# A change to a kernel

A Trainium2 kernel in Tile for eight cores. Each change is traced through the code before it is run; then its result is given, and at the end why.

## The inputs

From the reference program:

~~~python
kernel_name = 'mk_adj_seq_d1_adj_r2_a7f8b7'
~~~

The reference program's inputs, by name, type and shape, before any split over the cores:

~~~text
x: bfloat16 [8, 1024, 256]
adj: bfloat16 [8, 1024, 1024]
L0_gnn_Wq: bfloat16 [256, 256]
L0_gnn_bq: bfloat16 [256]
L0_gnn_Wk: bfloat16 [256, 256]
L0_gnn_bk: bfloat16 [256]
L0_gnn_Wv: bfloat16 [256, 256]
L0_gnn_bv: bfloat16 [256]
L0_gnn_Wo: bfloat16 [256, 256]
L0_gnn_bo: bfloat16 [256]
L0_gnn_gamma: bfloat16 [256]
L0_gnn_beta: bfloat16 [256]
~~~

## The kernel

This version passes the check below.

~~~python
import math
import concourse.bass as bass
from concourse import mybir
from concourse.libnrt import ArmIdentity, PhysicalAddress, get_dma_mask_from_physical
from concourse.masks import make_identity
BF = mybir.dt.bfloat16
F32 = mybir.dt.float32
AF = mybir.ActivationFunctionType
OP = mybir.AluOpType
N, D, H, DK = 1024, 256, 8, 32
NT = N // 128
CH = [(0, 2), (2, 2), (4, 2), (6, 1), (7, 1)]
SCALE = 1.0 / math.sqrt(DK)
LOGICAL = [ArmIdentity(k, n=128).logical for k in range(128)]
def input_shard_spec():
    b = ("core_a", "core_b", "hbm")
    return {"x": (b, None, None), "adj": (b, None, None)}
def kernel(tc, ins, outs):
    nc = tc.nc
    x, adj, out = ins["x"][:, :, :], ins["adj"][:, :, :], outs[0][:, :, :]
    W = {k: ins["L0_gnn_W" + k][:, :] for k in "qkvo"}
    B = {k: ins["L0_gnn_b" + k][:] for k in "qkvo"}
    with (
        tc.tile_pool(name="const", bufs=1) as cp,
        tc.tile_pool(name="work", bufs=6) as wp,
        tc.tile_pool(name="small", bufs=4) as sp,
        tc.tile_pool(name="ps_s", bufs=3, space=bass.MemoryType.PSUM) as ps_s,
        tc.tile_pool(name="ps_o", bufs=1, space=bass.MemoryType.PSUM) as ps_o,
        tc.tile_pool(name="ps_m", bufs=1, space=bass.MemoryType.PSUM) as ps_m,
    ):
        ident = cp.tile([128, 128], BF, name="ident")
        make_identity(nc, ident[:])
        xr = x[0].rearrange("(p t) d -> p t d", t=NT)
        ar = adj[0].rearrange("(p t) k -> p t k", t=NT)
        xs = [cp.tile([128, 2, D], BF, name=f"xs{i}") for i in range(4)]
        wn = {k: cp.tile([128, 2, D], BF, name=f"wn_{k}") for k in "qkvo"}
        adjn = [cp.tile([128, nt, N], BF, name=f"adjn{c}") for c, (_, nt) in enumerate(CH)]
        bqk = cp.tile([4, 128], BF, name="bqk")
        bv2 = cp.tile([2, 128], BF, name="bv2")
        bo = cp.tile([1, D], BF, name="bo")
        gb = cp.tile([128, 2, D], BF, name="gb")
        def load_x(eng, i):
            eng.dma_start(xs[i][:], xr[:, 2 * i : 2 * i + 2, :])
        def load_w(eng, k):
            eng.dma_start(wn[k][:], W[k].rearrange("(a p) d -> p a d", p=128))
        def load_adj(eng, c):
            t0, nt = CH[c]
            eng.dma_start(adjn[c][:], ar[:, t0 : t0 + nt, :])
        load_x(nc.sync, 0)
        load_w(nc.scalar, "k")
        load_w(nc.sync, "q")
        nc.scalar.dma_start(bqk[0:2, :], B["q"].rearrange("(g p) -> g p", p=128))
        nc.scalar.dma_start(bqk[2:4, :], B["k"].rearrange("(g p) -> g p", p=128))
        load_x(nc.sync, 1)
        load_x(nc.sync, 2)
        load_x(nc.sync, 3)
        load_w(nc.sync, "v")
        load_adj(nc.sync, 0)
        load_adj(nc.sync, 1)
        load_w(nc.sync, "o")
        nc.sync.dma_start(bv2[:], B["v"].rearrange("(g p) -> g p", p=128))
        nc.sync.dma_start(bo[:], B["o"].unsqueeze(0))
        nc.sync.dma_start(gb[:, 0, :], ins["L0_gnn_gamma"][:].unsqueeze(0).to_broadcast([128, D]))
        nc.sync.dma_start(gb[:, 1, :], ins["L0_gnn_beta"][:].unsqueeze(0).to_broadcast([128, D]))
        for c in range(2, len(CH)):
            load_adj(nc.sync, c)
        one = cp.tile([128, 128], BF, name="one")
        nc.vector.memset(one[:], 1.0)
        mhalf = cp.tile([128, 2], F32, name="mhalf")
        nc.vector.memset(mhalf[:], -0.5)
        warm = sp.tile([128, 1], F32, name="warm")
        nc.scalar.activation(warm[:], mhalf[:, 0:1], AF.Exp)
        wT = {k: cp.tile([128, 2, D], BF, name=f"wT_{k}") for k in "qkvo"}
        xT = cp.tile([128, 2, N], BF, name="xT")
        qT = cp.tile([128, 2, N], BF, name="qT")
        kT = cp.tile([128, 2, N], BF, name="kT")
        v_sb = cp.tile([128, NT, H, DK + 1], BF, name="v_sb")
        nc.vector.memset(v_sb[:, :, :, DK : DK + 1], 1.0)
        adjT = [cp.tile([128, NT, nt, 128], BF, name=f"adjT{c}") for c, (_, nt) in enumerate(CH)]
        bT = cp.tile([128, 4], F32, name="bT")
        bvT = cp.tile([128, 2], BF, name="bvT")
        brow = cp.tile([1, D], BF, name="brow")
        onat = [cp.tile([128, nt, 2, 128], BF, name=f"onat{c}") for c, (_, nt) in enumerate(CH)]
        oT = [cp.tile([128, 2, nt * 128], BF, name=f"oT{c}") for c, (_, nt) in enumerate(CH)]
        ysb = [cp.tile([128, nt, D], BF, name=f"ysb{c}") for c, (_, nt) in enumerate(CH)]
        recv = [cp.tile([128, 8, nt * D], BF, name=f"recv{c}") for c, (_, nt) in enumerate(CH)]
        outv = out.rearrange("r (p t) d -> p r t d", t=NT)
        S_, V_ = nc.scalar, nc.vector
        LAST = len(CH) - 1
        fins = {}
        def ps(pool, shape, dt):
            if pool == "s":
                return ps_s.tile(shape, dt, name="s_ps", tag="s")
            if pool == "o":
                return ps_o.tile(shape, dt, name="o_ps", tag="o")
            return ps_m.tile(shape, dt, name="m_ps", tag="m")
        def evict(eng, dst, src, bias=None):
            if eng is nc.scalar:
                if bias is None:
                    nc.scalar.copy(dst, src)
                else:
                    nc.scalar.activation(dst, src, AF.Identity, bias=bias)
            elif bias is None:
                nc.vector.tensor_copy(dst, src)
            else:
                nc.vector.tensor_scalar(dst, src, bias, None, op0=OP.add)
        def w_mm(pt, k, gs):
            for a in range(2):
                for n, g in enumerate(gs):
                    nc.tensor.transpose(
                        pt[:, a, n * 128 : (n + 1) * 128], wn[k][:, g, a * 128 : (a + 1) * 128], ident[:]
                    )
        def x_mm(pt, i):
            for a in range(2):
                for j in range(2):
                    nc.tensor.transpose(
                        pt[:, a, j * 128 : (j + 1) * 128], xs[i][:, j, a * 128 : (a + 1) * 128], ident[:]
                    )
        def proj_mm(pp, k, g, i):
            for a in range(2):
                nc.tensor.matmul(
                    pp, wT[k][:, a, g * 128 : (g + 1) * 128], xT[:, a, i * 256 : (i + 1) * 256], start=(a == 0), stop=(a == 1)
                )
        def w_step(k, pool="m"):
            pt = ps(pool, [128, 2, 256], BF)
            w_mm(pt, k, [0, 1])
            return lambda: evict(V_, wT[k][:], pt[:])
        def wkq1_step():
            pt = ps("m", [128, 2, 2, 128], BF)
            w_mm(pt[:, 0], "k", [1])
            w_mm(pt[:, 1], "q", [1])
            def ev():
                evict(V_, wT["k"][:, :, 128:256], pt[:, 0])
                evict(V_, wT["q"][:, :, 128:256], pt[:, 1])
            return ev
        def p_step(k, g, pairs, pool="m"):
            pp = ps(pool, [128, len(pairs) * 256], F32)
            for n, i in enumerate(pairs):
                proj_mm(pp[:, n * 256 : (n + 1) * 256], k, g, i)
            dst = (kT if k == "k" else qT)[:, g, pairs[0] * 256 : (pairs[-1] + 1) * 256]
            col = (2 if k == "k" else 0) + g
            return lambda: evict(V_, dst, pp[:], bias=bT[:, col : col + 1])
        def v_step(i, pool="m"):
            pp = ps(pool, [128, 2, D], F32)
            for j in range(2):
                for a in range(2):
                    nc.tensor.matmul(
                        pp[:, j, :], xT[:, a, (2 * i + j) * 128 : (2 * i + j + 1) * 128], wT["v"][:, a, :],
                        start=(a == 0), stop=(a == 1),
                    )
            return lambda: evict(
                V_, v_sb[:, 2 * i : 2 * i + 2, :, 0:DK], pp[:].rearrange("p t (h d) -> p t h d", h=H)
            )
        def brow_step():
            pt = ps("m", [128, 2], BF)
            nc.tensor.transpose(pt[:], bv2[:], ident[0:2, 0:2])
            nc.vector.tensor_copy(bvT[:], pt[:])
            pb = ps("m", [1, D], F32)
            for a in range(2):
                nc.tensor.matmul(pb[:], bvT[:, a : a + 1], wT["o"][:, a, :], start=(a == 0), stop=False)
            nc.tensor.matmul(pb[:], one[0:1, 0:1], bo[:], start=False, stop=True)
            return lambda: evict(V_, brow[:], pb[:])
        def adj_step(c, hf, pool="m"):
            nt = CH[c][1]
            nj = 8 // nt
            pt = ps(pool, [128, nj, nt, 128], BF)
            src = adjn[c][:].rearrange("p t (k j) -> p t j k", j=NT)
            for j in range(nj):
                for t in range(nt):
                    nc.tensor.transpose(pt[:, j, t, :], src[:, t, hf * nj + j, :], ident[:])
            return lambda: nc.vector.tensor_scalar(
                adjT[c][:, hf * nj : hf * nj + nj, :, :], pt[:], 1e-8, None, op0=OP.max
            )
        def o_step(c, gs):
            nt = CH[c][1]
            pt = ps("m", [128, len(gs), nt, 128], BF)
            for n, g in enumerate(gs):
                for t in range(nt):
                    nc.tensor.transpose(pt[:, n, t, :], onat[c][:, t, g, :], ident[:])
            return lambda: evict(
                V_, oT[c][:, gs[0] : gs[-1] + 1, :], pt[:].rearrange("p g t q -> p g (t q)")
            )
        def y_step(c):
            t0, nt = CH[c]
            py = ps("m", [128, nt, D], F32)
            for t in range(nt):
                tt = t0 + t
                nc.tensor.matmul(py[:, t, :], ident[:], xs[tt // 2][:, tt % 2, :], start=True, stop=False)
                nc.tensor.matmul(py[:, t, :], one[0:1, 0:128], brow[:], start=False, stop=False)
                for g in range(2):
                    nc.tensor.matmul(
                        py[:, t, :], oT[c][:, g, t * 128 : (t + 1) * 128], wT["o"][:, g, :],
                        start=False, stop=(g == 1),
                    )
            def ev():
                st = sp.tile([128, nt, 6], F32, name="st")
                mv = sp.tile([128, nt, 2], F32, name="mv")
                rs = sp.tile([128, nt], F32, name="rs")
                z = sp.tile([128, nt, D], F32, name="z")
                for t in range(nt):
                    nc.vector.bn_stats(st[:, t, :], py[:, t, :])
                for t in range(nt):
                    nc.vector.bn_aggr(mv[:, t, :], st[:, t, :])
                nc.vector.tensor_scalar(rs[:], mv[:, :, 1], 1e-5, None, op0=OP.add)
                nc.gpsimd.tensor_tensor(rs[:], rs[:], mhalf[:, 0:nt], op=OP.pow)
                for t in range(nt):
                    nc.vector.scalar_tensor_tensor(
                        z[:, t, :], py[:, t, :], mv[:, t, 0:1], gb[:, 0, :], op0=OP.subtract, op1=OP.mult
                    )
                def fin():
                    for t in range(nt):
                        nc.vector.scalar_tensor_tensor(
                            ysb[c][:, t, :], z[:, t, :], rs[:, t : t + 1], gb[:, 1, :], op0=OP.mult, op1=OP.add
                        )
                fins[c] = fin
            return ev
        with tc.collective(
            replica_groups=[list(range(8))], shared_outs=[r[:] for r in recv], sems=len(CH)
        ) as cc:
            def exchange(c):
                t0, nt = CH[c]
                for arm in tc.SwitchCoreId([mybir.EngineType.Pool, mybir.EngineType.SP], n=128):
                    me = arm.logical % 8
                    base = int(arm) // 8 * 8
                    zero = next(PhysicalAddress.from_phys(k) for k in range(base, base + 8) if LOGICAL[k] % 8 == 0)
                    if me:
                        cc.remote_dma(
                            recv[c][:, me, :],
                            ysb[c][:].rearrange("p t d -> p (t d)"),
                            remote_sem=cc.sems[c],
                            pid=zero.pnc,
                            routing_id=zero.rid,
                            dma_engine_mask=get_dma_mask_from_physical(arm.pa.phys, zero.phys),
                        )
                    else:
                        total = sum(
                            bin(get_dma_mask_from_physical(k, zero.phys)).count("1")
                            for k in range(base, base + 8)
                            if k != zero.phys
                        )
                        if c == 0:
                            cc.wait_entry_barrier(synchronizes=[recv[0][:]])
                        cc.wait_inc(cc.sems[c], total, acquire=[recv[c][:]])
                        nc.sync.dma_start(outv[:, 0, t0 : t0 + nt, :], ysb[c][:])
                        nc.sync.dma_start(
                            outv[:, 1:8, t0 : t0 + nt, :],
                            recv[c][:, 1:8, :].rearrange("p r (t d) -> p r t d", t=nt),
                        )
            bats = []
            for c, (t0, nt) in enumerate(CH):
                for g in range(2):
                    nb = 2 * nt
                    bats += [(c, g, i, nb) for i in range(nb)]
            n = len(bats)
            sps, pes, pms, ops = {}, {}, {}, {}
            def score(b):
                c, g, i, nb = bats[b]
                t0, nt = CH[c]
                nk = NT // nb
                s = [ps("s", [128, 2, nk, nt * 128], F32) for _ in range(2)]
                for k2 in range(nk):
                    kt = i * nk + k2
                    for h in range(4):
                        r = h * DK
                        nc.tensor.matmul(
                            s[h // 2][:, h % 2, k2, :],
                            kT[r : r + DK, g, kt * 128 : (kt + 1) * 128],
                            qT[r : r + DK, g, t0 * 128 : (t0 + nt) * 128],
                            start=True,
                            stop=True,
                        )
                sps[b] = s
            def soft(b):
                pes[b] = wp.tile([128, 4, 512], BF, name="pe")
                s = sps.pop(b)
                for pr in range(2):
                    nc.scalar.activation(
                        pes[b][:, 2 * pr : 2 * pr + 2, :],
                        s[pr][:].rearrange("p h k q -> p h (k q)"),
                        AF.Exp,
                        scale=SCALE,
                    )
            def mask(b, eng, lo, hi):
                c, g, i, nb = bats[b]
                nt = CH[c][1]
                nk = NT // nb
                if b not in pms:
                    pms[b] = wp.tile([128, 4, nk, nt * 128], BF, name="pm")
                eng.tensor_tensor(
                    pms[b][:, lo:hi].rearrange("p h k q -> p h (k q)"),
                    pes[b][:, lo:hi, :],
                    adjT[c][:, i * nk : (i + 1) * nk, :, :]
                    .rearrange("p k t q -> p (k t q)")
                    .unsqueeze(1)
                    .to_broadcast([128, hi - lo, 512]),
                    op=OP.mult,
                )
            def pv(b):
                c, g, i, nb = bats[b]
                nt = CH[c][1]
                nk = NT // nb
                if i == 0:
                    ops[c, g] = ps("o", [128, nt, 4, DK + 1], F32)
                o, pm = ops[c, g], pms[b]
                for h in range(4):
                    for k2 in range(nk):
                        kt = i * nk + k2
                        for t in range(nt):
                            nc.tensor.matmul(
                                o[:, t, h, :],
                                pm[:, h, k2, t * 128 : (t + 1) * 128],
                                v_sb[:, kt, g * 4 + h, :],
                                start=(i == 0 and k2 == 0 and h == 0 and t == 0),
                                stop=(i == nb - 1 and k2 == nk - 1 and h == 3 and t == nt - 1),
                                skip_group_check=True,
                            )
            def norm(b):
                c, g, i, nb = bats[b]
                nt = CH[c][1]
                if i == nb - 1:
                    o = ops[c, g]
                    rc = sp.tile([128, nt, 4, 1], F32, name="rc")
                    nc.vector.reciprocal(rc[:], o[:, :, :, DK : DK + 1])
                    nc.vector.tensor_tensor(
                        onat[c][:, :, g, :].rearrange("p t (h d) -> p t h d", h=4),
                        o[:, :, :, 0:DK],
                        rc[:].to_broadcast([128, nt, 4, DK]),
                        op=OP.mult,
                    )
            ET = mybir.EngineType
            with tc.manual_schedule(engines={ET.PE, ET.DVE, ET.Activation, ET.Pool}):
                wu = ps("m", [128, 512], F32)
                for _ in range(16):
                    nc.tensor.matmul(wu[:, 0:128], one[:], one[:], start=True, stop=True)
                wx = ps("s", [128, 2, 2, 512], BF)
                w_mm(wx[:, 0, :, 0:128], "k", [0])
                x_mm(wx[:, 1, :, 0:256], 0)
                w_mm(wx[:, 0, :, 128:256], "q", [0])
                evict(V_, wT["k"][:, :, 0:128], wx[:, 0, :, 0:128])
                evict(S_, xT[:, :, 0:256], wx[:, 1, :, 0:256])
                evict(V_, wT["q"][:, :, 0:128], wx[:, 0, :, 128:256])
                x1 = ps("o", [128, 2, 256], BF)
                x_mm(x1, 1)
                evict(S_, xT[:, :, 256:512], x1[:])
                bp = ps("m", [128, 4], BF)
                nc.tensor.transpose(bp[:], bqk[:], ident[0:4, 0:4])
                nc.vector.tensor_copy(bT[:], bp[:])
                kq = ps("s", [128, 2, 512], F32)
                proj_mm(kq[:, 0, 0:256], "k", 0, 0)
                proj_mm(kq[:, 1, 0:256], "q", 0, 0)
                evict(V_, kT[:, 0, 0:256], kq[:, 0, 0:256], bias=bT[:, 2:3])
                evict(S_, qT[:, 0, 0:256], kq[:, 1, 0:256], bias=bT[:, 0:1])
                x2 = ps("s", [128, 2, 2, 512], BF)
                x_mm(x2[:, 0, :, 0:256], 2)
                x_mm(x2[:, 0, :, 256:512], 3)
                evict(V_, xT[:, :, 512:1024], x2[:, 0, :, 0:512])
                score(0)
                p_step("k", 0, [1])()
                w_mm(x2[:, 1, :, 0:256], "v", [0, 1])
                evict(V_, wT["v"][:], x2[:, 1, :, 0:256])
                A, C = {}, {}
                A[0] = [lambda: p_step("k", 0, [2, 3], "o")]
                C[0] = [lambda: adj_step(0, 0)]
                A[1] = [lambda: v_step(0, "o"), wkq1_step]
                C[1] = [lambda: adj_step(0, 1, "o")]
                A[2] = [lambda: p_step("k", 1, [0, 1]), lambda: p_step("q", 1, [0, 1], "o")]
                C[2] = [lambda: v_step(1)]
                A[3] = [lambda: v_step(2, "o"), lambda: p_step("k", 1, [2, 3])]
                C[3] = [lambda: v_step(3, "o")]
                A[4] = [lambda: p_step("q", 0, [1])]
                A[5] = [lambda: adj_step(1, 0)]
                A[6] = [lambda: adj_step(1, 1)]
                A[7] = [lambda: w_step("o")]
                C[7] = [brow_step]
                A[8] = [lambda: p_step("q", 0, [2, 3])]
                C[8] = [lambda: p_step("q", 1, [2, 3])]
                PV = {4: [0, 1], 5: [2, 3], 6: [4]}
                nxt = 5
                for w in range(7, n + 2):
                    PV[w] = []
                    while nxt <= w - 2 and nxt < n and len(PV[w]) < 2:
                        PV[w].append(nxt)
                        nxt += 1
                def put(d, w, f):
                    d.setdefault(w, []).append(f)
                post, mid = {}, {}
                f = 0
                for c, (t0, nt) in enumerate(CH):
                    nb = 2 * nt
                    if c > 1:
                        put(A, f - 3, lambda c=c: adj_step(c, 0))
                        if nt == 2:
                            put(A, f - 1, lambda c=c: adj_step(c, 1))
                    if c < LAST:
                        put(A, f + 2 * nb + 2, lambda c=c: o_step(c, [0, 1]))
                        put(C, f + 2 * nb + 2, lambda c=c: y_step(c))
                        post[f + 2 * nb + 3] = lambda c=c: (fins[c](), exchange(c))
                    else:
                        put(A, f + nb + 2, lambda c=c: o_step(c, [0]))
                    f += 2 * nb
                def dmask(b):
                    if b < n - 1:
                        mask(b, nc.vector, 2 if pool2(b) else 1, 4)
                    else:
                        mask(b, nc.vector, 2, 4)
                def pool2(b):
                    return b % 2 == 1 and 4 < b < n - 3
                for w in range(n + 2):
                    if w < n:
                        soft(w)
                    evs = [fn() for fn in A.get(w, [])]
                    if evs:
                        evs.pop(0)()
                    if 1 <= w <= n:
                        dmask(w - 1)
                    for e in evs:
                        e()
                    pvs = PV.get(w, [])
                    for b in pvs[:1]:
                        pv(b)
                        norm(b)
                    if w + 1 < n:
                        score(w + 1)
                    for fn in C.get(w, []):
                        fn()()
                    for b in pvs[1:]:
                        pv(b)
                        norm(b)
                    if w < n - 1:
                        mask(w, nc.gpsimd, 0, 2 if pool2(w) else 1)
                    elif w == n - 1:
                        mask(w, nc.vector, 0, 2)
                    if w in post:
                        post[w]()
                o_step(LAST, [1])()
                y_step(LAST)()
                fins[LAST]()
                exchange(LAST)
~~~

## The check

Each version is built for the chip and then run in the instruction-level simulator with its race detector on. The run must end, and the outputs must be finite and agree with the reference within bounds. A version can fail by a data race, a semaphore race, a deadlock, NaN or inf, wrong values, a read of memory that it has not written, or a refusal by the build. The simulator fills memory that was never written with NaN and refuses most reads of bytes that still belong to an earlier tile. Tile gives a tile its slot at its first write; tiles of one tag take their slots in the order in which the code first writes them, while other ready work may be reordered; a deadlock over slots is found when the kernel is built. The race detector takes semaphore waits and drains, with what follows from them, as order. Queue order serves between TensorE's matmuls and transposes, except in the row-tile case below; on another engine it does not order a compute instruction's write after an earlier compute instruction's read, whatever the distance. It also counts as data races, when nothing orders them, two engines on one PSUM bank and 32-partition quadrant, reads included; two matmuls from different row tiles of one tiling mode into one bank and quadrant; and two Pool instructions in which different Q7 cores both read or both write the same 16 partitions, the cores being counted from each operand's start partition. A wait on an engine's compute instruction covers its earlier compute instructions. Most reads of SBUF or PSUM bytes last written under another tensor's name are refused, padding included.

## Change 1, to the kernel above

~~~diff
--- before.py
+++ after.py
@@ -47,8 +47,8 @@
             t0, nt = CH[c]
             eng.dma_start(adjn[c][:], ar[:, t0 : t0 + nt, :])
         load_x(nc.sync, 0)
-        load_w(nc.scalar, "k")
-        load_w(nc.sync, "q")
+        nc.scalar.dma_start(wn["k"][:, 0, :], W["k"][0:128, :])
+        nc.sync.dma_start(wn["q"][:, 0, :], W["q"][0:128, :])
         nc.scalar.dma_start(bqk[0:2, :], B["q"].rearrange("(g p) -> g p", p=128))
         nc.scalar.dma_start(bqk[2:4, :], B["k"].rearrange("(g p) -> g p", p=128))
         load_x(nc.sync, 1)
@@ -56,6 +56,8 @@
         load_x(nc.sync, 3)
         load_w(nc.sync, "v")
         load_adj(nc.sync, 0)
+        nc.sync.dma_start(wn["k"][:, 1, :], W["k"][128:256, :])
+        nc.sync.dma_start(wn["q"][:, 1, :], W["q"][128:256, :])
         load_adj(nc.sync, 1)
         load_w(nc.sync, "o")
         nc.sync.dma_start(bv2[:], B["v"].rearrange("(g p) -> g p", p=128))
@@ -171,49 +173,55 @@
             return lambda: nc.vector.tensor_scalar(
                 adjT[c][:, hf * nj : hf * nj + nj, :, :], pt[:], 1e-8, None, op0=OP.max
             )
-        def o_step(c, gs):
+        def o_step(c, gs, pool="m"):
             nt = CH[c][1]
-            pt = ps("m", [128, len(gs), nt, 128], BF)
+            pt = ps(pool, [128, len(gs), nt, 128], BF)
             for n, g in enumerate(gs):
                 for t in range(nt):
                     nc.tensor.transpose(pt[:, n, t, :], onat[c][:, t, g, :], ident[:])
             return lambda: evict(
                 V_, oT[c][:, gs[0] : gs[-1] + 1, :], pt[:].rearrange("p g t q -> p g (t q)")
             )
-        def y_step(c):
+        pys = {}
+        def y_res(c, pool="m"):
             t0, nt = CH[c]
-            py = ps("m", [128, nt, D], F32)
+            py = pys[c] = ps(pool, [128, nt, D], F32)
             for t in range(nt):
                 tt = t0 + t
-                nc.tensor.matmul(py[:, t, :], ident[:], xs[tt // 2][:, tt % 2, :], start=True, stop=False)
-                nc.tensor.matmul(py[:, t, :], one[0:1, 0:128], brow[:], start=False, stop=False)
-                for g in range(2):
+                nc.tensor.matmul(py[:, t, :], ident[:], xs[tt // 2][:, tt % 2, :], start=(t == 0), stop=False,
+                                 skip_group_check=True)
+                nc.tensor.matmul(py[:, t, :], one[0:1, 0:128], brow[:], start=False, stop=False, skip_group_check=True)
+        def y_proj(c, gs):
+            nt = CH[c][1]
+            for t in range(nt):
+                for g in gs:
                     nc.tensor.matmul(
-                        py[:, t, :], oT[c][:, g, t * 128 : (t + 1) * 128], wT["o"][:, g, :],
-                        start=False, stop=(g == 1),
-                    )
-            def ev():
-                st = sp.tile([128, nt, 6], F32, name="st")
-                mv = sp.tile([128, nt, 2], F32, name="mv")
-                rs = sp.tile([128, nt], F32, name="rs")
-                z = sp.tile([128, nt, D], F32, name="z")
-                for t in range(nt):
-                    nc.vector.bn_stats(st[:, t, :], py[:, t, :])
-                for t in range(nt):
-                    nc.vector.bn_aggr(mv[:, t, :], st[:, t, :])
-                nc.vector.tensor_scalar(rs[:], mv[:, :, 1], 1e-5, None, op0=OP.add)
-                nc.gpsimd.tensor_tensor(rs[:], rs[:], mhalf[:, 0:nt], op=OP.pow)
+                        pys[c][:, t, :], oT[c][:, g, t * 128 : (t + 1) * 128], wT["o"][:, g, :],
+                        start=False, stop=(g == 1), skip_group_check=True,
+                    )
+        def y_ln(c):
+            nt = CH[c][1]
+            py = pys[c]
+            st = sp.tile([128, nt, 6], F32, name="st")
+            mv = sp.tile([128, nt, 2], F32, name="mv")
+            rs = sp.tile([128, nt], F32, name="rs")
+            z = sp.tile([128, nt, D], F32, name="z")
+            for t in range(nt):
+                nc.vector.bn_stats(st[:, t, :], py[:, t, :])
+            for t in range(nt):
+                nc.vector.bn_aggr(mv[:, t, :], st[:, t, :])
+            nc.vector.tensor_scalar(rs[:], mv[:, :, 1], 1e-5, None, op0=OP.add)
+            nc.gpsimd.tensor_tensor(rs[:], rs[:], mhalf[:, 0:nt], op=OP.pow)
+            for t in range(nt):
+                nc.vector.scalar_tensor_tensor(
+                    z[:, t, :], py[:, t, :], mv[:, t, 0:1], gb[:, 0, :], op0=OP.subtract, op1=OP.mult
+                )
+            def fin():
                 for t in range(nt):
                     nc.vector.scalar_tensor_tensor(
-                        z[:, t, :], py[:, t, :], mv[:, t, 0:1], gb[:, 0, :], op0=OP.subtract, op1=OP.mult
-                    )
-                def fin():
-                    for t in range(nt):
-                        nc.vector.scalar_tensor_tensor(
-                            ysb[c][:, t, :], z[:, t, :], rs[:, t : t + 1], gb[:, 1, :], op0=OP.mult, op1=OP.add
-                        )
-                fins[c] = fin
-            return ev
+                        ysb[c][:, t, :], z[:, t, :], rs[:, t : t + 1], gb[:, 1, :], op0=OP.mult, op1=OP.add
+                    )
+            fins[c] = fin
         with tc.collective(
             replica_groups=[list(range(8))], shared_outs=[r[:] for r in recv], sems=len(CH)
         ) as cc:
@@ -332,24 +340,27 @@
                 wu = ps("m", [128, 512], F32)
                 for _ in range(16):
                     nc.tensor.matmul(wu[:, 0:128], one[:], one[:], start=True, stop=True)
-                wx = ps("s", [128, 2, 2, 512], BF)
-                w_mm(wx[:, 0, :, 0:128], "k", [0])
-                x_mm(wx[:, 1, :, 0:256], 0)
-                w_mm(wx[:, 0, :, 128:256], "q", [0])
-                evict(V_, wT["k"][:, :, 0:128], wx[:, 0, :, 0:128])
-                evict(S_, xT[:, :, 0:256], wx[:, 1, :, 0:256])
-                evict(V_, wT["q"][:, :, 0:128], wx[:, 0, :, 128:256])
+                wk0 = ps("s", [128, 2, 128], BF)
+                w_mm(wk0, "k", [0])
+                evict(V_, wT["k"][:, :, 0:128], wk0[:])
+                x0 = ps("s", [128, 2, 256], BF)
+                x_mm(x0, 0)
+                evict(S_, xT[:, :, 0:256], x0[:])
+                wq0 = ps("s", [128, 2, 128], BF)
+                w_mm(wq0, "q", [0])
+                evict(V_, wT["q"][:, :, 0:128], wq0[:])
                 x1 = ps("o", [128, 2, 256], BF)
                 x_mm(x1, 1)
-                evict(S_, xT[:, :, 256:512], x1[:])
                 bp = ps("m", [128, 4], BF)
                 nc.tensor.transpose(bp[:], bqk[:], ident[0:4, 0:4])
                 nc.vector.tensor_copy(bT[:], bp[:])
-                kq = ps("s", [128, 2, 512], F32)
-                proj_mm(kq[:, 0, 0:256], "k", 0, 0)
-                proj_mm(kq[:, 1, 0:256], "q", 0, 0)
-                evict(V_, kT[:, 0, 0:256], kq[:, 0, 0:256], bias=bT[:, 2:3])
-                evict(S_, qT[:, 0, 0:256], kq[:, 1, 0:256], bias=bT[:, 0:1])
+                kp = ps("s", [128, 256], F32)
+                proj_mm(kp[:], "k", 0, 0)
+                qp = ps("s", [128, 256], F32)
+                proj_mm(qp[:], "q", 0, 0)
+                evict(V_, kT[:, 0, 0:256], kp[:], bias=bT[:, 2:3])
+                evict(S_, qT[:, 0, 0:256], qp[:], bias=bT[:, 0:1])
+                evict(V_, xT[:, :, 256:512], x1[:])
                 x2 = ps("s", [128, 2, 2, 512], BF)
                 x_mm(x2[:, 0, :, 0:256], 2)
                 x_mm(x2[:, 0, :, 256:512], 3)
@@ -383,7 +394,7 @@
                         nxt += 1
                 def put(d, w, f):
                     d.setdefault(w, []).append(f)
-                post, mid = {}, {}
+                D1, D2 = {}, {}
                 f = 0
                 for c, (t0, nt) in enumerate(CH):
                     nb = 2 * nt
@@ -391,13 +402,19 @@
                         put(A, f - 3, lambda c=c: adj_step(c, 0))
                         if nt == 2:
                             put(A, f - 1, lambda c=c: adj_step(c, 1))
-                    if c < LAST:
-                        put(A, f + 2 * nb + 2, lambda c=c: o_step(c, [0, 1]))
-                        put(C, f + 2 * nb + 2, lambda c=c: y_step(c))
-                        post[f + 2 * nb + 3] = lambda c=c: (fins[c](), exchange(c))
-                    else:
-                        put(A, f + nb + 2, lambda c=c: o_step(c, [0]))
+                    e = f + 2 * nb + 1
+                    if c < LAST - 1:
+                        put(C, e + 1, lambda c=c: put(D1, e_of[c] + 2, o_step(c, [0, 1])))
+                        put(C, e + 2, lambda c=c: y_res(c))
+                        put(C, e + 3, lambda c=c: y_proj(c, [0, 1]))
+                        put(D2, e + 4, lambda c=c: y_ln(c))
+                        put(D2, e + 5, lambda c=c: (fins[c](), exchange(c)))
                     f += 2 * nb
+                e_of = {}
+                f = 0
+                for c, (t0, nt) in enumerate(CH):
+                    e_of[c] = f + 4 * nt + 1
+                    f += 4 * nt
                 def dmask(b):
                     if b < n - 1:
                         mask(b, nc.vector, 2 if pool2(b) else 1, 4)
@@ -405,16 +422,19 @@
                         mask(b, nc.vector, 2, 4)
                 def pool2(b):
                     return b % 2 == 1 and 4 < b < n - 3
-                for w in range(n + 2):
-                    if w < n:
-                        soft(w)
+                for w in range(n):
+                    soft(w)
                     evs = [fn() for fn in A.get(w, [])]
+                    for fn in D1.get(w, []):
+                        fn()
                     if evs:
                         evs.pop(0)()
-                    if 1 <= w <= n:
+                    if w:
                         dmask(w - 1)
                     for e in evs:
                         e()
+                    for fn in D2.get(w, []):
+                        fn()
                     pvs = PV.get(w, [])
                     for b in pvs[:1]:
                         pv(b)
@@ -422,17 +442,32 @@
                     if w + 1 < n:
                         score(w + 1)
                     for fn in C.get(w, []):
-                        fn()()
+                        e = fn()
+                        if e:
+                            e()
                     for b in pvs[1:]:
                         pv(b)
                         norm(b)
                     if w < n - 1:
                         mask(w, nc.gpsimd, 0, 2 if pool2(w) else 1)
-                    elif w == n - 1:
-                        mask(w, nc.vector, 0, 2)
-                    if w in post:
-                        post[w]()
-                o_step(LAST, [1])()
-                y_step(LAST)()
-                fins[LAST]()
-                exchange(LAST)
+                p, l = LAST - 1, LAST
+                o_step(p, [0, 1], "s")()
+                y_res(p, "s")
+                y_res(l)
+                y_proj(p, [0, 1])
+                mask(n - 1, nc.vector, 0, 2)
+                dmask(n - 2)
+                pv(n - 2)
+                mask(n - 1, nc.vector, 2, 4)
+                o_step(l, [0], "s")()
+                pv(n - 1)
+                y_proj(l, [0])
+                norm(n - 1)
+                y_ln(p)
+                o_step(l, [1], "s")()
+                y_proj(l, [1])
+                fins[p]()
+                exchange(p)
+                y_ln(l)
+                fins[l]()
+                exchange(l)
~~~

### Trace

1. Hunks in order, without judgement.
   - Loads: `wn["k"]` and `wn["q"]` are loaded as halves `[:, 0, :]` and `[:, 1, :]`. The second halves go on sync after `load_adj(nc.sync, 0)`.
   - `o_step` gains a `pool` argument. `y_step` becomes `y_res` (allocates `pys[c]`, pool "m" by default), `y_proj` and `y_ln`. One `start=(t == 0)` per py bank.
   - Prologue: `wx` and `kq` are replaced by `wk0`, `x0`, `wq0`, `kp`, `qp`, all tag "s" (3 slots). The x1 eviction moves to DVE, after the kp eviction.
   - Schedule tables: `post` goes. `D1`, `D2` and `e_of` appear; o, y_res, y_proj, y_ln and fin/exchange are spread over windows e+1 to e+5.
   - Loop: runs w = 0..n-1, with D1 entries before the first A eviction and D2 entries after the A evictions.
   - Tail: chunks 3 and 4 are finished by hand, using tags "s", "m" and "o".

2. Weight halves. The old view `"(a p) d -> p a d"` puts rows 0..127 at a=0 and rows 128..255 at a=1, so `W["k"][0:128, :]` and `[128:256, :]` fill the same bytes. The early transposes use g=0 and read `wn[k][:, 0, ...]`. g=1 is first read by `wkq1_step` in window 1, and Tile orders that read after its DMA. Nothing is unwritten.

3. Prologue slots. Is there a cycle among the three "s" slots? In write order: wk0, x0, wq0, then kp reuses wk0's slot, qp reuses x0's, x2 reuses wq0's. The wk0 and wq0 evictions on DVE and the x0 eviction on ACT are all written before kp. score(0) takes two more slots, those of kp and qp, whose evictions precede it. x1 holds the sole "o" slot until `evict(V_, xT[:, :, 256:512], x1[:])`, and the next "o" user is A[0]. `p_step("k", 0, [1])` reads xT columns 256..511, which that eviction has written. `w_mm(wk0, "k", [0])` indexes the tile `[:, a, 0:128]`, inside [128, 2, 128]. The prologue closes.

4. Accumulation in `y_res`. For nt=2, py is [128, 2, 256] F32, 2 KiB, one bank. The Trainium skill's PSUM page states that a `first_mm` clears the bits of the whole bank on the written quadrants. Only t=0 starts, and t=1's first matmul finds clear bits and overwrites. Later matmuls add. The values are sound.

5. Window numbers. nt = 2, 2, 2, 1, 1 gives nb = 4, 4, 4, 2, 2 and 8, 8, 8, 4, 4 batches, so n = 32. f at loop entry is 0, 8, 16, 24, 28. `e = f + 2 * nb + 1` gives 9, 17, 25, 29, 33, and `e_of[c] = f + 4 * nt + 1` agrees. PV puts [0,1], [2,3], [4] in windows 4, 5, 6, then batch w-2 in window w. Batch 7 is thus finished in window 9, where its norm writes onat[0].
   - c=0: o_step transposes in C[10], its eviction in D1[11], `y_res` in C[11], `y_proj` in C[12], `y_ln` in D2[13], fin and exchange in D2[14].
   - c=1: 18, 19, 19, 20, 21, 22.
   - c=2: 26, 27, 27, 28, 29, 30.

6. The D1 insertion while running: C[10] calls `put(D1, 11, ...)`, before window 11 reads D1. The closure is present in time, and `put` returns None, which `if e:` skips.

7. Who holds the one "m" slot (`ps_m`, bufs=1)? From C[10] the o tile holds it until its D1[11] eviction. `y_res(0)` then writes `pys[0]` into it in C[11]. Window 12 has no A entry. The reads of `pys[0]` that finish its life are `bn_stats(st[:, t, :], py[:, t, :])` and the `scalar_tensor_tensor` in `y_ln(0)`, which is D2[13].
   Does another "m" tile get written before that? The A entries for adjacency are `put(A, f - 3, lambda c=c: adj_step(c, 0))` for c > 1: c=2 has f=16, giving A[13]. `adj_step` uses pool "m" by default. So windows coincide, and the order inside window 13 decides.

8. Window 13 by hand.
   - `evs = [fn() for fn in A.get(w, [])]` runs `adj_step(2, 0)`: PE transposes into a fresh "m" tile, and returns a DVE `tensor_scalar`.
   - `evs.pop(0)()` issues that `tensor_scalar` on DVE, reading the transposes' output.
   - dmask(12) on DVE.
   - `for fn in D2.get(w, [])` then issues `y_ln(0)` on DVE, the last reads of `pys[0]`.
   The first transpose needs the only "m" slot, which `pys[0]` keeps until `y_ln(0)` has read it. `y_ln(0)` sits behind the adjacency `tensor_scalar` on DVE, and that waits on the transposes.

9. Could reordering free it? The code is inside `tc.manual_schedule(engines={ET.PE, ET.DVE, ET.Activation, ET.Pool})`, so PE and DVE keep the written order, and the VectorE queue is strict FIFO in the Trainium skill. Tiles of one tag also take slots in the order of first writes: o tile, `pys[0]`, adjacency tile. There is no second buffer in `ps_m`, and `adj_step(2, 0)` was put with no pool argument. The cycle is PE transpose → release of `pys[0]` → `y_ln(0)` → DVE `tensor_scalar` → PE transpose. It holds whatever the timing.

10. Does the kernel before the change show why it was free? There `y_step` in C[10] was called as `fn()()`, so all reads of py were issued in that same window, and A[13] found "m" released. The delay to e+4 is what makes the lifetime cross A[13].

11. Other crossings. c=1: `y_ln(1)` in D2[21], and A[21] = `adj_step(3, 0)` because f=24: the same cycle again. c=2: `y_ln(2)` in D2[29], while the last adjacency is A[25] for c=4, clear. A[15] (`adj_step(2, 1)`) falls between, clear.

12. Tail, briefly. Batch 29 is finished in window 31, so onat[4] for g=0 exists before `o_step(l, [0], "s")`. Both mask halves of batches 30 and 31 are written before their `pv`. "s" holds the score pair until soft(31), whose exps come earlier, plus the o tile and py[3]; each release needed is issued earlier. `y_res(l)` takes "m" after `y_ln(2)`. No second fault is evident there.

13. Weighing. The loads, prologue, accumulation flags and tail close. The single-slot "m" cycle at window 13, repeated at 21, is certain because the engines' orders are fixed. It is a slot cycle, met at build time, before any values or races can be judged. The forecast is a deadlock.

Verdict before the run: it deadlocks (chance of passing: 3 in 100).

### Result

The version deadlocked.

~~~text
concourse.bass_interp.DeadlockException: Deadlock detected!
Tile m_ps_815 (needed by I-816, InstMatmult from kernel.py::172) is waiting for a slot of tag 'm' of pool 'ps_m' (bufs=1); all of that tag's slots are held by m_ps_769.
If the tiles on a line above must be live at the same time, raise bufs= for their tag or give some of them another tag.
Core 0, ins I-817, InstMatmult from kernel.py::172 deadlocked waiting for instruction I-816, InstMatmult from kernel.py::172 to start in instruction I-817
Core 0, ins I-818, InstMatmult from kernel.py::172 deadlocked waiting for instruction I-817, InstMatmult from kernel.py::172 to start in instruction I-818
Core 0, ins I-820, InstMatmult from kernel.py::172 deadlocked waiting for instruction I-819, InstMatmult from kernels/tile_own_8
~~~

## Trying a fix

Steps 8 and 9 found this. The held `m_ps_769` is `pys[0]`; the waiting `m_ps_815` and I-816, at line 172, are `adj_step(2, 0)` and its transpose. The adjacency step must follow `y_ln`; one window later also mends window 21 of step 11.

~~~diff
--- before.py
+++ after.py
@@ -400,5 +400,5 @@
                     nb = 2 * nt
                     if c > 1:
-                        put(A, f - 3, lambda c=c: adj_step(c, 0))
+                        put(A, f - 2, lambda c=c: adj_step(c, 0))
                         if nt == 2:
                             put(A, f - 1, lambda c=c: adj_step(c, 1))
~~~

The adjacency steps now fall in windows 14, 22 and 26. `y_ln(0)` and `y_ln(1)` precede the first two; the third is evicted before C[26] needs "m". `adjT` is still complete before batches 16, 24 and 28. The second half stays in window 15. The main risk is a fault hidden in the hand-written tail, where `dmask(n - 2)` merely repeats window 31's values; its slots and queue orders appear to close. Chance of passing: 88 in 100.

The patched version passed the check.

The pass confirms that moving the first adjacency step one window later cures the fault; the patched version was not run on a chip. It gives up one window of lead for three chunks. Chunk 4 did not need that, since nothing holds "m" in window 25. Issuing the D2 entries ahead of the A list is another place to mend, not tried.

## Why change 1 failed

The deciding rule is that a second tile of a single-slot tag cannot be written until every reader of the first is done, and under `tc.manual_schedule` a reader written later on a fixed engine order cannot be brought forward. It comes from `ps_m` with `bufs=1`. Before the change `y_step` in window 10 issued its py reads at once through `fn()()`, so window 13 found the slot free.

On a chip. The build stops while the instructions are being ordered, so no program exists and nothing reaches a chip.

The trace in hindsight. The forecast was right, by the right cause; steps 7 to 9 decided it. The second meeting, in step 11, was not seen in a run of its own, since the message shows the first; the patched version does not have it, because f - 2 moves that entry to window 22. The pass also bears out steps 3, 4 and 12, as those lines stand unchanged in the patched version.

To carry over. When a change stretches the life of a tile in a single-slot tag across several windows of a hand-ordered loop, list every other user of that tag in each window between first write and last read. In the last window, compare the order of the two calls within it.
